# A change to a kernel

A Trainium2 kernel in raw Bass. Each change is traced through the code before it is run; then its result is given, and at the end why.

## The inputs

From the reference program:

~~~python
kernel_name = 'mk_recurrent_d2_jaxref_r8_4e01af'
~~~

The reference program's inputs, by name, type and shape:

~~~text
L0_attn_x: float32 [4, 1024, 128]
L0_attn_W_in: float32 [512, 128]
L0_attn_conv_w: float32 [256, 1, 4]
L0_attn_conv_b: float32 [256]
L0_attn_W_x: float32 [32, 256]
L0_attn_W_dt: float32 [256, 256]
L0_attn_b_dt: float32 [256]
L0_attn_A_log: float32 [16]
L0_attn_D_param: float32 [256]
L0_attn_W_out: float32 [128, 256]
L0_attn_ln_g: float32 [256]
L0_attn_ln_b: float32 [256]
L0_ffn_wg: float32 [128, 8]
L0_ffn_W: float32 [8, 128, 128]
L0_ffn_b: float32 [8, 128]
L1_attn_Wq: float32 [128, 128]
L1_attn_bq: float32 [128]
L1_attn_Wk: float32 [128, 128]
L1_attn_bk: float32 [128]
L1_attn_Wv: float32 [128, 128]
L1_attn_bv: float32 [128]
L1_attn_Wo: float32 [128, 128]
L1_attn_bo: float32 [128]
L1_ffn_gate_w: float32 [128, 8]
L1_ffn_w1: float32 [8, 128, 512]
L1_ffn_w2: float32 [8, 512, 128]
~~~

## The kernel

This version passes the check below. Parts that the changes do not touch are left out, as marked.

~~~python
from contextlib import ExitStack
import numpy as np
import concourse.bass as bass
from concourse import mybir
F32 = mybir.dt.float32
BF16 = mybir.dt.bfloat16
I32 = mybir.dt.int32
ALU = mybir.AluOpType
ACT = mybir.ActivationFunctionType
AX_X = mybir.AxisListType.X
P = 128
B, T, D = 4, 1024, 128
NBLK = T // P
HALF = T // 2
DI, NH2 = 256, 2
NS = 16
TAPS = 4
E = 8
CAP0 = B * T // E
K1 = 2 * T // E
H, HD = 16, 8
HG = 4
HID = 512
EPS = 1e-5
PARTS = 96
LOWEST = float(np.finfo(np.float32).min)
ONE_BITS = 29
def mixed_layers(nc, t, out):
    with ExitStack() as ctx:
        def sb(name, shape, dt=F32, stack=ctx):
            return stack.enter_context(nc.sbuf_tensor(name, shape, dt))
        def sem(name):
            return ctx.enter_context(nc.semaphore(name))
        ps = ctx.enter_context(nc.psum_tensor("ps", [P, 8, HALF], F32))
        def banks(b, n, parts=P):
            return ps[0:parts, b:b + n, :].rearrange("p b c -> p (b c)")
# ... lines 37 to 41 left out
        ident = sb("ident", [P, P])
# ... lines 43 to 45 left out
        pick = sb("pick", [PARTS, 2 * NS, P], BF16)
# ... lines 47 to 52 left out
        gate1 = sb("gate1", [P, B, NBLK, E])
# ... lines 54 to 86 left out
        bc = sb0("bc", [PARTS, T], BF16)
        mid = sb0("mid", [PARTS, T], BF16)
        rest = sb0("rest", [PARTS, T])
# ... lines 90 to 101 left out
        gate0 = sb0("gate0", [P, NBLK, PARTS])
        gateT = sb0("gateT", [E, T])
        gparts = sb0("gparts", [PARTS, T], BF16)
# ... lines 105 to 107 left out
        cos = sb("cos", [P, T])
        sin = sb("sin", [P, T])
        w_qk = sb("w_qk", [P, 4, P])
        b_qk = sb("b_qk", [P, 5])
# ... lines 112 to 114 left out
        xT = sb("xT", [P, T])
        q_op = sb("q_op", [PARTS, H, T], BF16)
        k_op = sb("k_op", [PARTS, H, T], BF16)
# ... lines 118 to 123 stand in the diff
        o_T = sb("o_T", [P, T])
        rsum = sb("rsum", [P, NBLK, HG])
        att = sb("att", [P, NBLK, P])
        attT = sb("attT", [P, T])
        s1T = sb("s1T", [P, T])
        w1 = [sb(f"w1_{i}", [P, HID]) for i in range(2)]
        w2 = [sb(f"w2_{i}", [P, HID // P, D]) for i in range(2)]
        acc_bf = sb("acc_bf", [P, T], BF16)
        silu_bf = sb("silu_bf", [P, T], BF16)
        gpad = sb("gpad", [P, NBLK, PARTS])
        gparts1 = sb("gparts1", [PARTS, T], BF16)
# ... lines 135 to 137 left out
        step = sb("step", [P, B, E], I32)
        over_thr = sb("over_thr", [P, B, NBLK, E], BF16)
        at_thr = sb("at_thr", [P, B, NBLK, E], BF16)
# ... lines 141 to 157 stand in the diff
        def S(name):
            if name not in sems:
                sems[name] = sem(name)
            return sems[name]
        loads = [
            (ident[:], t["ident"]), (before_tok[:], t["before_tok"]), (pick[:], t["pick"]),
# ... lines 164 to 170 left out
        loads1 = [
            (cos[:], t["cos"]), (sin[:], t["sin"]), (w_qk[:], t["w_qk"]), (b_qk[:], t["b_qk"]), (w_v[:], t["w_v"]),
            (b_v[:], t["b_v"].partition_broadcast(P)), (w_o[:], t["w_o"]),
# ... lines 174 to 180 stand in the diff
        conv_b, b_dt, ln_g, ln_b, d_par = (chan[:, i, :] for i in range(5))
        def alone(engine):
            engine.sem_inc(S("passed"), 1)
        block = ctx.enter_context(nc.Block())
        @block.sync
        def _(sp):
            for b in range(B):
                sp.dma_start(x_all[:, b], t["x"][b].rearrange("(k p) d -> p k d", p=P)).then_inc(S("x_loaded"), 16)
            for dst, src in loads:
                sp.dma_start(dst, src).then_inc(S("w_loaded"), 16)
            sp.wait_ge(S("probs_ready"), 2 * B)
            for dst, src in loads1:
                sp.dma_start(dst, src).then_inc(S("w1_loaded"), 16)
            def store_parts(b, i):
                sp.wait_ge(S("qk_parts_ready"), 2 * b + i + 1)
# ... lines 196 to 220 stand in the diff
        @block.gpsimd
        def _(pool):
            pool.wait_ge(S("w_loaded"), N_LOADS)
            for k in range(TAPS):
                i = nc.gpsimd.tensor_tensor(w_tap[:, k, :], w_in[:, 0:DI], tap_b[:, k, :], ALU.mult)
            i.then_inc(S("taps_ready"), 1)
            pool.sem_inc(S("hc_ready"), 2)
            def times_c(i, n):
# ... lines 229 to 231 left out
                nc.gpsimd.tensor_tensor(hc[i][:, 1], hs[i][:, 1], c_sb[i][:], ALU.mult).then_inc(S("hc_ready"), 1)
            with pool.Fori(0, B) as b:
                pool.wait_ge(S("u1_ready"), b + 1)
                nc.gpsimd.tensor_tensor(hc[0][:], hs[1][:], dA[0][:], ALU.subtract).then_inc(S("lost_ready"), 1)
                with pool.Fori(0, NS // 2) as s2:
# ... lines 237 to 239 left out
        def _(act):
# ... lines 241 to 243 left out
            act.sem_inc(S("c_ready"), 1)
            act.wait_ge(S("setup"), 1)
            def decay(i, s, n):
                act.wait_ge(S("scanned"), n + 1)
                act.wait_ge(S("dt_seen"), 1)
                A(dA[i][:, :, 1:], dt_[:, :, 1:], ACT.Exp, scale=a_neg[:, bass.ds(s, 1)]).then_inc(S("decay_ready"), 1)
            def keep_c(i, n):
                act.wait_ge(S("c_ps"), n + 1)
                act.wait_ge(S("hc_ready"), n + 1)
                A(c_sb[i][:], banks(2, 2), ACT.Copy).then_inc(S("c_ready"), 1)
            with act.Fori(0, B) as b:
# ... lines 255 to 257 left out
                A(xnT[:, TAPS - 1:], banks(0, 2), ACT.Copy).then_inc(S("xnT_ready"), 1)
                act.wait_ge(S("z_ps"), b + 1)
                A(zs[:].rearrange("p h t -> p (h t)"), banks(2, 4), ACT.Silu).then_inc(S("zs_ready"), 1)
                act.wait_ge(S("conv_ps"), 2 * b + 1)
                A(xc[:, 1, :], banks(6, 2), ACT.Silu, bias=conv_b[:, 1:2]).then_inc(S("xc_ready"), 1)
                act.wait_ge(S("conv_ps"), 2 * b + 2)
                A(xc[:, 0, :], banks(0, 2), ACT.Silu, bias=conv_b[:, 0:1]).then_inc(S("xc_ready"), 1)
# ... lines 265 to 267 left out
                for h in range(NH2):
                    A(dt_[:, h, :], banks(2 + 2 * h, 2), ACT.Abs, bias=b_dt[:, h:h + 1]).then_inc(S("abs_ready"), 1)
                act.wait_ge(S("bc_ps"), b + 1)
                A(bc[:], banks(0, 2, PARTS), ACT.Copy).then_inc(S("part1"), 1)
# ... lines 272 to 276 left out
                A(bc[32:64, :], rest[32:64, :], ACT.Copy)
                A(mid[64:96, :], rest[64:96, :], ACT.Copy).then_inc(S("part2"), 1)
                act.wait_ge(S("gateT_ps"), b + 1)
                A(gateT[:], banks(0, 2, E), ACT.Copy)
                A(gparts[:], banks(0, 2, PARTS), ACT.Copy).then_inc(S("part1"), 1)
                act.wait_ge(S("rest_ready"), 2 * b + 2)
                A(gparts[32:64, :], rest[32:64, :], ACT.Copy)
                A(mid[64:96, :], rest[64:96, :], ACT.Copy).then_inc(S("part2"), 1)
                act.wait_ge(S("ffn_done"), b * E + E + 2)
                A(s_gT[:], banks(6, 2), ACT.Silu).then_inc(S("s_g_ready"), 1)
                act.wait_ge(S("dt_ready"), b + 1)
                with act.Fori(0, NS // 2) as s2:
# ... lines 289 to 292 left out
                A(hs[0][:].rearrange("p h t -> p (h t)"), banks(4, 4), ACT.Copy).then_inc(S("y_ready"), 1)
# ... lines 294 to 296 left out
                A(c_sb[0][:], banks(2, 2), ACT.Ln, bias=eps_col[:]).then_inc(S("lnvar"), 1)
# ... lines 298 to 306 left out
                A(xnT[:, TAPS - 1:], banks(0, 2), ACT.Copy).then_inc(S("xnT_ready"), 1)
                act.wait_ge(S("lg_ready"), 2 * b + 2)
                A(ex[:], lg[:], ACT.Exp).then_inc(S("ex_ready"), 1)
            act.sem_inc(S("hid_ready"), 2)
            act.sem_inc(S("gate_sb_ready"), 1)
            act.wait_ge(S("w1_loaded"), N_LOADS1)
# ... lines 313 to 328 stand in the diff
                A(top_parts[:, 1, :], top_rest[:], ACT.Copy).then_inc(S("top_part2"), 1)
                def exps(i, m):
                    act.wait_ge(S("pv_done"), m + 1)
                    for j in range(HG):
                        act.wait_ge(S("sT_ps"), m * HG + j + 1)
                        A(big[i][:, j, :], banks(2 * TILE[i * HG + j], 2), ACT.Exp, scale=HD ** -0.5).then_inc(S("exp_done"), 1)
                def keep_o(ng):
                    act.wait_ge(S("pv_done"), ng * 8 + 8 + 2)
                    A(o_T[:], banks(6, 2), ACT.Copy).then_inc(S("o_ready"), 1)
                def exp_group(g, first=False):
# ... lines 339 to 343 left out
                    with act.Fori(1, NBLK // 2) as k2:
# ... lines 345 to 347 left out
                with act.Fori(1, H // HG) as g:
                    exp_group(g)
                keep_o(b * 4 + 3)
                act.wait_ge(S("attT_ps"), b + 1)
# ... lines 352 to 376 stand in the diff
            V.memset(eps_col[:], EPS)
            V.memset(ones_bf[:], 1.0)
            V.memset(zeros_bf[:], 0.0)
# ... lines 380 to 384 left out
            V.tensor_scalar(a_neg[:], a_exp[:], -1.0, None, ALU.mult).then_inc(S("setup"), 1)
            dve.sem_inc(S("scanned"), 2)
            dve.sem_inc(S("b_used"), 1)
            dve.sem_inc(S("c_used"), 1)
            dve.sem_inc(S("parts_ready"), 1)
            dve.sem_inc(S("dt_seen"), 1)
            dve.wait_ge(S("x_loaded"), 16 * B)
            dve.wait_ge(S("w_loaded"), N_LOADS)
            def norm(b, n):
# ... lines 394 to 397 left out
                alone(dve)
# ... lines 399 to 404 left out
                for k in range(NBLK):
                    i = V.tensor_scalar(xn[:, k, :], x_all[:, b, k, :], mv[:, k, 0:1], rstd[:, k:k + 1],
                                        ALU.subtract, ALU.mult)
                i.then_inc(S("xn_ready"), 1)
            def router(b, n, bank, result):
                logits = ps[:, bank, 0:NBLK * E].rearrange("p (k e) -> p k e", e=E)
                dve.wait_ge(S("lg_ps"), n + 1)
                V.tensor_reduce(m8[:], logits, AX_X, ALU.max).then_inc(S("m8_ready"), 1)
                dve.wait_ge(S("m8_ready"), n + 1)
                V.tensor_tensor(lg[:], logits, over(m8[:], 2, E), ALU.subtract).then_inc(S("lg_ready"), 1)
                dve.wait_ge(S("ex_ready"), n + 1)
                V.tensor_reduce(s8[:], ex[:], AX_X, ALU.add).then_inc(S("s8_ready"), 1)
# ... lines 417 to 419 left out
                V.tensor_tensor(result, ex[:], over(r8[:], 2, E), ALU.mult).then_inc(S("probs_ready"), 1)
                dve.wait_ge(S("probs_ready"), n + 1)
            def remainders(parts, n):
                dve.wait_ge(S("part1"), n + 1)
                dve.wait_ge(S("parts_ready"), n + 1)
                V.tensor_tensor(rest[:], banks(0, 2, PARTS), parts[:], ALU.subtract).then_inc(S("rest_ready"), 1)
                dve.wait_ge(S("rest_ready"), n + 1)
                dve.wait_ge(S("part2"), n + 1)
                V.tensor_tensor(parts[64:96, :], rest[64:96, :], mid[64:96, :], ALU.subtract).then_inc(S("parts_ready"), 1)
            def times_c(i, n):
# ... lines 430 to 432 left out
                V.tensor_tensor(hc[i][:, 0], hs[i][:, 0], banks(2, 2), ALU.mult).then_inc(S("c_used"), 1)
            def scan_step(i, n, first=False):
# ... lines 435 to 437 left out
                V.tensor_tensor(hs[i][:], dtx[:], over(banks(0, 2), 1, NH2), ALU.mult).then_inc(S("b_used"), 1)
# ... lines 439 to 443 left out
                V.tensor_tensor_scan(h, dA[i][:].rearrange("p h t -> p (h t)"), h, 0.0,
                                     ALU.mult, ALU.add).then_inc(S("scanned"), 1)
            with dve.Fori(0, B) as b:
                norm(b, 2 * b)
                router(b, 2 * b, 0, probs0[:])
                V.tensor_reduce(pmax[:], probs0[:], AX_X, ALU.max).then_inc(S("pmax_ready"), 1)
# ... lines 450 to 452 left out
                V.tensor_tensor(eqw[:], eqw[:], over(rank_w[:], 1, NBLK), ALU.mult).then_inc(S("eqw_ready"), 1)
                dve.wait_ge(S("eqw_ready"), b + 1)
                V.tensor_reduce(first[:], eqw[:], AX_X, ALU.max).then_inc(S("first_ready"), 1)
# ... lines 456 to 459 left out
                V.tensor_tensor(pos[:], ps[:, 6, 0:NBLK * E].rearrange("p (k e) -> p k e", e=E),
                                over(taken[:], 1, NBLK), ALU.add).then_inc(S("pos_ready"), 1)
                dve.wait_ge(S("pos_ready"), b + 1)
                dve.wait_ge(S("choice_f32_ready"), b + 1)
                V.scalar_tensor_tensor(kept[:], pos[:], float(CAP0), choice[:], ALU.is_lt, ALU.mult).then_inc(S("kept_ready"), 1)
# ... lines 465 to 475 left out
                V.tensor_scalar(hs[1][:], dA[0][:], 1.0, -1.0, ALU.add, ALU.add).then_inc(S("u1_ready"), 1)
                remainders(gparts, 2 * b + 1)
                dve.wait_ge(S("ln_ready"), b + 1)
                V.tensor_tensor(hs[0][:], hs[0][:], dA[1][:], ALU.add).then_inc(S("relu_ln_ready"), 1)
# ... lines 480 to 483 left out
                V.tensor_tensor(dt_[:], hs[0][:], hc[0][:], ALU.subtract).then_inc(S("dt_ready"), 1)
                dve.wait_ge(S("dt_ready"), b + 1)
                V.tensor_tensor(dtx[:], dt_[:], xc[:], ALU.mult).then_inc(S("dtx_ready"), 1)
                for e in range(E):
                    dve.wait_ge(S("gate_ps"), b * E + e + 1)
                    dve.wait_ge(S("ffn_done"), b * E + e + 1)
                    V.tensor_tensor(xg[e % 2][:], xnT[:, TAPS - 1:], banks(2 + 2 * (e % 2), 2), ALU.mult).then_inc(S("xg_ready"), 1)
                scan_step(0, b * NS, first=True)
                scan_step(1, b * NS + 1)
                with dve.Fori(1, NS // 2) as s2:
# ... lines 494 to 497 left out
                V.tensor_tensor(hs[1][:], hs[0][:], over(banks(0, 2), 1, NH2), ALU.subtract).then_inc(S("yc_ready"), 1)
                dve.wait_ge(S("yc_ready"), b + 1)
                dve.wait_ge(S("yrstd_ready"), b + 1)
                V.tensor_tensor(hc[0][:], hs[1][:], over(c_sb[1][:], 1, NH2), ALU.mult).then_inc(S("yn_ready"), 1)
                dve.wait_ge(S("yg_ready"), b + 1)
                for h in range(NH2):
                    i = V.scalar_tensor_tensor(hc[0][:, h, :], xc[:, h, :], d_par[:, h:h + 1], hc[1][:, h, :], ALU.mult, ALU.add)
                i.then_inc(S("yd_ready"), 1)
                dve.wait_ge(S("yd_ready"), b + 1)
                V.tensor_tensor(hc[1][:], hc[0][:], zs[:], ALU.mult).then_inc(S("mix_ready"), 1)
                dve.wait_ge(S("s0_ps"), b + 1)
                V.tensor_tensor(c_sb[0][:], s_gT[:], banks(0, 2), ALU.mult).then_inc(S("sg_ready"), 1)
                dve.wait_ge(S("sgT_ps"), b + 1)
                V.tensor_tensor(x_all[:, b].rearrange("p k d -> p (k d)"), x_all[:, b].rearrange("p k d -> p (k d)"),
                                banks(2, 2), ALU.add).then_inc(S("x1_ready"), 1)
                dve.wait_ge(S("x1_ready"), b + 1)
                alone(dve)
# ... lines 515 to 518 left out
            dve.wait_ge(S("probs_ready"), 2 * B)
            V.memset(thr[:], 0)
            V.memset(bit[:], 1 << ONE_BITS)
            V.memset(gpad[:], 0.0)
# ... lines 523 to 531 stand in the diff
            with dve.Fori(0, ONE_BITS + 1) as i:
                dve.wait_ge(S("thr_step"), i + 1)
                V.tensor_tensor(cand[:], thr[:], bit[:], ALU.bitwise_or).then_inc(S("cand_ready"), 1)
# ... lines 535 to 537 left out
                V.scalar_tensor_tensor(step[:], ps[:, 0, 0:B * E].rearrange("p (b e) -> p b e", e=E), float(K1), bit[:],
                                       ALU.is_ge, ALU.mult).then_inc(S("step_ready"), 1)
# ... lines 540 to 546 left out
            V.tensor_scalar(need[:], ps[:, 0, 0:B * E].rearrange("p (b e) -> p b e", e=E), -1.0, float(K1),
                            ALU.mult, ALU.add).then_inc(S("need_ready"), 1)
# ... lines 549 to 552 left out
            V.tensor_tensor(picked[:], picked[:], at_thr[:], ALU.mult).then_inc(S("need_ready"), 1)
            dve.wait_ge(S("need_ready"), 3)
            V.tensor_tensor(picked[:], picked[:], over_thr[:], ALU.add).then_inc(S("need_ready"), 1)
            dve.wait_ge(S("need_ready"), 4)
            V.tensor_tensor(gate1[:], picked[:], probs[:], ALU.mult).then_inc(S("need_ready"), 1)
            dve.wait_ge(S("need_ready"), 5)
# ... lines 559 to 594 stand in the diff
                dve.wait_ge(S("top_part2"), b + 1)
                V.tensor_tensor(top_parts[:, 2, :], top_rest[:], top_parts[:, 1, :], ALU.subtract).then_inc(S("top_parts_ready"), 1)
                dve.wait_ge(S("v_ready"), b + 1)
                def group_v(g):
                    dve.wait_ge(S("pv_done"), (b * 4 + g) * 8 + 2)
                    V.tensor_scalar(v_grp[:, :, :, 0:HD],
                                    v_tok[:, :, bass.ds(g * HG * HD, HG * HD)].rearrange("p k (j d) -> p k j d", j=HG),
                                    1.0, None, ALU.mult).then_inc(S("v_grp_ready"), 1)
                def divide(g):
                    ng = b * 4 + g
                    dve.wait_ge(S("o_ps"), ng + 1)
                    o = banks(6, 2).rearrange("p (k j c) -> p k j c", k=NBLK, j=HG)
                    V.reciprocal(rsum[:], o[:, :, :, HD]).then_inc(S("rsum_ready"), 1)
                    dve.wait_ge(S("rsum_ready"), ng + 1)
                    V.tensor_tensor(att[:, :, bass.ds(g * HG * HD, HG * HD)].rearrange("p k (j d) -> p k j d", j=HG),
                                    o[:, :, :, 0:HD], over(rsum[:], 3, HD), ALU.mult).then_inc(S("att_ready"), 1)
                group_v(0)
                with dve.Fori(1, H // HG) as g:
# ... lines 613 to 640 stand in the diff
                dve.wait_ge(S("sg1_ps"), b + 1)
                xb = x_all[:, b].rearrange("p k d -> p (k d)")
                V.tensor_tensor(xb, xb, banks(0, 2), ALU.add).then_inc(S("out_ready"), 1)
        @block.tensor
        def _(pe):
            M = nc.tensor.matmul
# ... lines 647 to 649 left out
            pe.sem_inc(S("summed"), 2)
            pe.sem_inc(S("ffn_done"), 2)
            cols = [slice(c * HALF, (c + 1) * HALF) for c in range(2)]
            def turn(src, bank):
                for k in range(NBLK):
                    i = nc.tensor.transpose(ps[:, bank + k // 4, (k % 4) * P:(k % 4 + 1) * P], src(k), ident[:])
                return i
            def logits(wg, bank):
                for k in range(NBLK):
                    i = M(ps[:, bank, k * E:(k + 1) * E], xnT[:, TAPS - 1 + k * P:TAPS - 1 + (k + 1) * P], wg[:],
                          start=True, stop=True)
                i.then_inc(S("lg_ps"), 1)
            def spread(s, bank, done):
                for c in range(2):
                    i = M(ps[:, bank + c, :], pick[:, s, :], bc[:, cols[c]], start=True, stop=True)
# ... lines 665 to 672 left out
            def sum_states(i, n):
                pe.wait_ge(S("hc_ready"), n + 3)
                pe.wait_ge(S("c_used"), n + 2)
                for h in range(NH2):
                    for c in range(2):
                        m = M(ps[:, 4 + 2 * h + c, :], ident[:], hc[i][:, h, cols[c]], start=False, stop=False,
# ... lines 679 to 784 left out
            def count(what, bank):
                for k in range(NBLK):
                    i = M(ps[:, bank, 0:B * E].rearrange("p (b e) -> p b e", e=E), ones_bf[:], what[:, :, k, :],
                          start=(k == 0), stop=(k == NBLK - 1))
                return i
            with pe.Fori(0, ONE_BITS + 1) as i:
# ... lines 791 to 795 left out
            M(ranks, before_tok[:], at_thr[:], start=True, stop=False, skip_group_check=True)
            for k in range(1, NBLK):
                i = M(ranks[:, :, k:, :], ones_bf[:], at_thr[:, :, 0:NBLK - k, :], start=False, stop=(k == NBLK - 1),
# ... lines 799 to 803 left out
            pe.sem_inc(S("pv_done"), 2)
            pe.sem_inc(S("exp_done"), EXP_AHEAD)
            pe.sem_inc(S("hid_used"), HID_AHEAD)
            with pe.Fori(0, B) as b:
                pe.wait_ge(S("xT_ready"), b + 1)
                for i in range(2):
                    for j in range(2):
                        for c in range(2):
                            m = M(ps[:, 4 * i + 2 * j + c, :], w_qk[:, 2 * i + j, :], xT[:, cols[c]], start=True, stop=True)
                    m.then_inc(S("qk_ps"), 1)
                pe.wait_ge(S("halves_ready"), 2 * b + 1)
# ... lines 815 to 832 stand in the diff
                    i = k % 2
                    for j in range(HG):
                        n = ((b * 4 + g) * 8 + k) * HG + j
                        pe.wait_ge(S("exp_done"), n + 1 - LAG[i * HG + j] + EXP_AHEAD)
                        for c in range(2):
                            m = M(ps[:, 2 * TILE[i * HG + j] + c, :], k_op[:, g * HG + j, k * P:(k + 1) * P],
                                  q_op[:, g * HG + j, cols[c]], start=True, stop=True)
                        m.then_inc(S("sT_ps"), 1)
                def sum_values(g, k):
                    pe.wait_ge(S("exp_done"), ((b * 4 + g) * 8 + k) * HG + HG + EXP_AHEAD)
                    for c in range(2):
                        for j in range(HG):
                            m = M(ps[32 * j:32 * j + 32, 6 + c, :], v_grp[:, k, j, :], big[k % 2][:, j, cols[c]],
                                  start=False, stop=False, skip_group_check=True)
                    m.then_inc(S("pv_done"), 1)
                def turn_o(g):
                    pe.wait_ge(S("o_ready"), b * 4 + g + 1)
                    turn(lambda k: o_T[:, k * P:(k + 1) * P], 6).then_inc(S("o_ps"), 1)
                    pe.wait_ge(S("att_ready"), b * 4 + g + 1)
                def score_group(g, first=False):
# ... lines 853 to 859 left out
                    for c in range(2):
                        M(ps[:, 6 + c, :], zeros_bf[:, 0:P], zeros_bf[:], start=True, stop=False, skip_group_check=True)
# ... lines 862 to 866 left out
                with pe.Fori(1, H // HG) as g:
                    score_group(g)
                sum_values(H // HG - 1, NBLK - 1)
                turn_o(H // HG - 1)
                pe.wait_ge(S("exp_done"), (b + 1) * P + EXP_AHEAD)
                turn(lambda k: att[:, k, :], 0).then_inc(S("attT_ps"), 1)
                pe.wait_ge(S("attT_ready"), b + 1)
# ... lines 874 to 915 stand in the diff
    inv = (np.float32(1.0) / np.float32(10000.0) ** (np.arange(0, HD, 2, dtype=np.float32) / np.float32(HD)))
    angle = np.arange(T, dtype=np.float32)[None, :] * inv[:, None].astype(np.float32)
    angle = np.tile(np.concatenate([angle, angle]), (H, 1)).astype(np.float32)
    sign = np.where(np.arange(P) % 2 == 0, -1.0, 1.0).astype(np.float32)[:, None]
    return {"cos": np.cos(angle), "sin": sign * np.sin(angle)}
def host_constants():
    i = np.arange(P)
    bf = mybir.dt.np(BF16)
    pick = np.zeros((PARTS, 2 * NS, P), np.float32)
    for s in range(2 * NS):
        for g in range(3):
            pick[32 * g + s, s, :] = 1.0
    return {
        "ident": np.eye(P, dtype=np.float32),
        "before_tok": (i[:, None] < i[None, :]).astype(bf),
        "pick": pick.astype(bf),
        **rotary_tables(),
        "q_tail": np.zeros((PARTS - 72, H, T), bf),
        "k_tail": np.concatenate([-np.ones((3, H, T), bf), np.zeros((PARTS - 75, H, T), bf)]),
# ... lines 935 to 977 left out
~~~

## The check

Each version is built for the chip and then run in the instruction-level simulator with its race detector on. The run must end, and the outputs must be finite and agree with the reference within bounds. A version can fail by a data race, a semaphore race, a deadlock, NaN or inf, wrong values, a read of memory that it has not written, or a refusal by the build. The simulator fills memory that was never written with NaN and refuses most reads of bytes that still belong to an earlier tile. The race detector takes semaphore waits and drains, with what follows from them, as order. Queue order serves between TensorE's matmuls and transposes, except in the row-tile case below; on another engine it does not order a compute instruction's write after an earlier compute instruction's read, whatever the distance. It also counts as data races, when nothing orders them, two engines on one PSUM bank and 32-partition quadrant, reads included; two matmuls from different row tiles of one tiling mode into one bank and quadrant; and two Pool instructions in which different Q7 cores both read or both write the same 16 partitions, the cores being counted from each operand's start partition. A wait on an engine's compute instruction covers its earlier compute instructions. Most reads of SBUF or PSUM bytes last written under another tensor's name are refused, padding included.

## Change 1, to the kernel above

~~~diff
--- before.py
+++ after.py
@@ -118,6 +118,7 @@
         big = [sb(f"big{i}", [P, HG, T]) for i in range(2)]
         v_tok = sb("v_tok", [P, NBLK, P])
         v_grp = sb("v_grp", [P, NBLK, HG, 32])
+        top_half = sb("top_half", [P, H * NBLK, 2])
         top = sb("top", [P, H * NBLK])
         top_parts = sb("top_parts", [P, 3, P], BF16)
         top_rest = sb("top_rest", [P, P])
@@ -141,17 +142,15 @@
         need = sb("need", [P, B, E])
         picked = sb("picked", [P, B, NBLK, E])
         flat = [t_[:].rearrange("p h t -> p (h t)") for t_ in big]
-        rot = [[flat[i][:, j * T:(j + 1) * T] for j in range(2)] for i in range(2)]
-        qk_parts = [flat[i][:, 2 * T:2 * T + 3 * T // 2].bitcast(BF16).rearrange("p (j t) -> p j t", j=3)
-                    for i in range(2)]
+        rot = [flat[0][:, j * T:(j + 1) * T] for j in range(2)]
+        qk_parts = [f[:, n:n + 3 * T // 2].bitcast(BF16).rearrange("p (j t) -> p j t", j=3)
+                    for f, n in ((flat[0], 2 * T), (flat[1], 0))]
+        hid = [flat[1][:, 3 * HALF + j * HALF:3 * HALF + (j + 1) * HALF] for j in range(4)]
+        weighted = flat[1][:, 7 * HALF:8 * HALF]
+        gate_sb = [o_T[:, j * HALF:(j + 1) * HALF] for j in range(2)]
+        grest = s1T[0:PARTS, :]
+        gmid = att[0:PARTS].rearrange("p k c -> p (k c)").bitcast(BF16)[:, 0:T]
         acc = attT
-        hid = [flat[0][:, j * T:(j + 1) * T] for j in range(4)]
-        gate_sb = [flat[1][:, j * T:(j + 1) * T] for j in range(2)]
-        grest = flat[1][0:PARTS, 2 * T:3 * T]
-        gmid = flat[1][0:PARTS, 3 * T:3 * T + T // 2].bitcast(BF16)
-        weighted = flat[1][:, 3 * T + HALF:4 * T]
-        top_run = [flat[i][:, 0:T].rearrange("p (k t) -> p k t", k=2) for i in range(2)]
-        half_sb = [flat[i][:, 7 * HALF:8 * HALF] for i in range(2)]
         parts_dram = nc.dram_tensor("parts_dram", (2, 3, P, T), BF16, kind="Internal").ap()
         top_dram = nc.dram_tensor("top_dram", (3, H * NBLK, P), BF16, kind="Internal").ap()
         sems = {}
@@ -174,7 +173,7 @@
             (q_op[72:PARTS], t["q_tail"]), (k_op[72:PARTS], t["k_tail"]),
         ]
         N_LOADS1 = 16 * len(loads1)
-        HID_AHEAD = 8
+        HID_AHEAD = 16
         EXP_AHEAD = 5
         TILE = (0, 1, 2, 0, 1, 2, 0, 1)
         LAG = (2, 2, 5, 3, 3, 3, 3, 3)
@@ -196,25 +195,27 @@
                 sp.dma_start(parts_dram[i].rearrange("j p t -> p j t"), qk_parts[i]).then_inc(S("parts_stored"), 16)
             with sp.Fori(0, B) as b:
                 sp.wait_ge(S("pv_done"), b * 32 + 2)
-                sp.dma_start(q_op[72:75], t["q_tail"][0:3]).then_inc(S("ops_loaded"), 16)
+                sp.dma_start(q_op[72:75], t["q_tail"][0:3]).then_inc(S("ops_loaded0"), 16)
                 store_parts(b, 0)
                 store_parts(b, 1)
                 sp.wait_ge(S("parts_stored"), 32 * b + 32)
-                for i in range(3):
-                    for j in range(3):
-                        r = (3 * i + j) * HD
-                        sp.dma_start(q_op[r:r + HD], parts_dram[0, i].rearrange("(h d) t -> d h t", d=HD)).then_inc(S("ops_loaded"), 16)
-                        sp.dma_start(k_op[r:r + HD], parts_dram[1, j].rearrange("(h d) t -> d h t", d=HD)).then_inc(S("ops_loaded"), 16)
+                for h0 in (0, H // 2):
+                    hh = slice(h0, h0 + H // 2)
+                    for i in range(3):
+                        for j in range(3):
+                            r = (3 * i + j) * HD
+                            sp.dma_start(q_op[r:r + HD, hh], parts_dram[0, i].rearrange("(h d) t -> d h t", d=HD)[:, hh]).then_inc(S(f"ops_loaded{h0}"), 16)
+                            sp.dma_start(k_op[r:r + HD, hh], parts_dram[1, j].rearrange("(h d) t -> d h t", d=HD)[:, hh]).then_inc(S(f"ops_loaded{h0}"), 16)
+                with sp.Fori(0, E // 2) as e2:
+                    for i in range(2):
+                        e = e2 * 2 + i
+                        sp.wait_ge(S("hid_used"), 8 * (b * E + e) - 8 + HID_AHEAD)
+                        sp.dma_start(w1[i][:], t["w1"][e]).then_inc(S(f"expert_loaded{i}"), 16)
+                        sp.dma_start(w2[i][:], t["w2"][e].rearrange("(m p) d -> p m d", p=P)).then_inc(S(f"expert_loaded{i}"), 16)
                 sp.wait_ge(S("top_parts_ready"), b + 1)
                 sp.dma_start(top_dram.rearrange("j r q -> r j q"), top_parts[:]).then_inc(S("top_stored"), 16)
                 sp.wait_ge(S("top_stored"), 16 * b + 16)
                 sp.dma_start(q_op[72:75], top_dram.rearrange("j (h k) q -> j h (k q)", h=H)).then_inc(S("top_loaded"), 16)
-                with sp.Fori(0, E // 2) as e2:
-                    for i in range(2):
-                        e = e2 * 2 + i
-                        sp.wait_ge(S("hid_used"), 4 * (b * E + e) - 4 + HID_AHEAD)
-                        sp.dma_start(w1[i][:], t["w1"][e]).then_inc(S(f"expert_loaded{i}"), 16)
-                        sp.dma_start(w2[i][:], t["w2"][e].rearrange("(m p) d -> p m d", p=P)).then_inc(S(f"expert_loaded{i}"), 16)
                 sp.wait_ge(S("out_ready"), b + 1)
                 sp.dma_start(out[b].rearrange("(k p) d -> p k d", p=P), x_all[:, b]).then_inc(S("stored"), 16)
             sp.wait_ge(S("stored"), 16 * B)
@@ -313,16 +314,30 @@
             with act.Fori(0, B) as b:
                 for i in range(2):
                     act.wait_ge(S("rot_ready"), 2 * b + i + 1)
-                    A(qk_parts[i][:, 0, :], rot[i][0], ACT.Copy).then_inc(S("qk_part1"), 1)
-                for i in range(2):
+                    A(qk_parts[i][:, 0, :], rot[0], ACT.Copy).then_inc(S("qk_part1"), 1)
                     act.wait_ge(S("qk_rest"), 2 * b + i + 1)
-                    A(qk_parts[i][:, 1, :], rot[i][1], ACT.Copy).then_inc(S("qk_part2"), 1)
-                with act.Fori(0, H) as h:
-                    for k in range(NBLK):
-                        n = b * P + h * NBLK + k
-                        act.wait_ge(S("s_ps"), n + 1)
-                        act.wait_ge(S("top_done"), n + 3)
-                        A(half_sb[k % 2], ps[:, 2 * (k % 4) + 1, :], ACT.Copy).then_inc(S("s_half"), 1)
+                    A(qk_parts[i][:, 1, :], rot[1], ACT.Copy).then_inc(S("qk_part2"), 1)
+                act.wait_ge(S("gpadT_ps"), b + 1)
+                A(gparts1[:], banks(4, 2, PARTS), ACT.Copy).then_inc(S("gpart1"), 1)
+                act.wait_ge(S("grest_ready"), b + 1)
+                A(gparts1[32:64, :], grest[32:64, :], ACT.Copy)
+                A(gmid[64:96, :], grest[64:96, :], ACT.Copy).then_inc(S("gpart2"), 1)
+                def expert(n):
+                    for c in range(2):
+                        act.wait_ge(S("gate1_ps"), 2 * n + c + 1)
+                        act.wait_ge(S("acc_done"), 2 * n + c + 1)
+                        A(gate_sb[c], ps[:, 5, :], ACT.Copy).then_inc(S("gate_sb_ready"), 1)
+                        for q in range(4):
+                            u = 8 * n + 4 * c + q
+                            act.wait_ge(S("hid_ps"), u + 1)
+                            act.wait_ge(S("hid_used"), u - 3 + HID_AHEAD)
+                            A(hid[q], ps[:, 3 + q % 2, :], ACT.Gelu_apprx_tanh).then_inc(S("hid_ready"), 1)
+                with act.Fori(0, E) as e:
+                    expert(b * E + e)
+                act.wait_ge(S("acc_done"), 2 * E * b + 2 * E + 2)
+                A(acc_bf[:], acc[:], ACT.Copy).then_inc(S("acc_bf_ready"), 1)
+                act.wait_ge(S("acc_bf_ready"), b + 1)
+                A(silu_bf[:], acc_bf[:], ACT.Silu).then_inc(S("silu_ready"), 1)
                 act.wait_ge(S("top_ps"), b + 1)
                 A(top_parts[:, 0, :], ps[:, 0, 0:P], ACT.Copy).then_inc(S("top_part1"), 1)
                 act.wait_ge(S("top_rest_ready"), b + 1)
@@ -352,25 +367,6 @@
                 A(attT[:], banks(0, 2), ACT.Copy).then_inc(S("attT_ready"), 1)
                 act.wait_ge(S("s1_ps"), b + 1)
                 A(s1T[:], banks(2, 2), ACT.Identity, bias=b_qk[:, 4:5]).then_inc(S("s1_ready"), 1)
-                act.wait_ge(S("gpadT_ps"), b + 1)
-                A(gparts1[:], banks(0, 2, PARTS), ACT.Copy).then_inc(S("gpart1"), 1)
-                act.wait_ge(S("grest_ready"), b + 1)
-                A(gparts1[32:64, :], grest[32:64, :], ACT.Copy)
-                A(gmid[64:96, :], grest[64:96, :], ACT.Copy).then_inc(S("gpart2"), 1)
-                with act.Fori(0, E // 2) as e2:
-                    for i in range(2):
-                        n = b * E + e2 * 2 + i
-                        act.wait_ge(S("gate1_ps"), n + 1)
-                        act.wait_ge(S("acc_done"), 2 * n + 2)
-                        A(gate_sb[i], banks(0, 2), ACT.Copy).then_inc(S("gate_sb_ready"), 1)
-                        for u in range(4):
-                            act.wait_ge(S("hid_ps"), 4 * n + u + 1)
-                            act.wait_ge(S("hid_used"), 4 * n + u - 3 + HID_AHEAD)
-                            A(hid[u], banks(2 + 2 * (u % 2), 2), ACT.Gelu_apprx_tanh).then_inc(S("hid_ready"), 1)
-                act.wait_ge(S("acc_done"), 2 * E * b + 2 * E + 4)
-                A(acc_bf[:], acc[:], ACT.Copy).then_inc(S("acc_bf_ready"), 1)
-                act.wait_ge(S("acc_bf_ready"), b + 1)
-                A(silu_bf[:], acc_bf[:], ACT.Silu).then_inc(S("silu_ready"), 1)
         @block.vector
         def _(dve):
             V = nc.vector
@@ -523,9 +519,8 @@
             V.memset(v_grp[:], 0.0).then_inc(S("setup1"), 1)
             dve.wait_ge(S("setup1"), 1)
             V.memset(v_grp[:, :, :, HD:HD + 1], 1.0).then_inc(S("setup1"), 1)
-            dve.sem_inc(S("top_done"), 4)
-            dve.sem_inc(S("top_out"), 2)
-            dve.sem_inc(S("acc_done"), 4)
+            dve.sem_inc(S("top_done"), 3)
+            dve.sem_inc(S("acc_done"), 2)
             dve.sem_inc(S("thr_step"), 1)
             def by_block(ap):
                 return over(ap, 2, NBLK)
@@ -559,36 +554,59 @@
             dve.wait_ge(S("w1_loaded"), N_LOADS1)
             with dve.Fori(0, B) as b:
                 V.tensor_scalar(xT[:], xn1T_all[:, b, :], 1.0, None, ALU.mult).then_inc(S("xT_ready"), 1)
+                for i in range(3):
+                    j = V.tensor_scalar(gpad[:, :, 32 * i:32 * i + E], gate1[:, b], 1.0, None, ALU.mult)
+                j.then_inc(S("gpad_ready"), 1)
                 for i in range(2):
+                    if i == 1:
+                        dve.wait_ge(S("qk_parts_ready"), 2 * b + 1)
                     dve.wait_ge(S("qk_ps"), 2 * b + i + 1)
-                    V.scalar_tensor_tensor(rot[i][0], banks(4 * i, 2), b_qk[:, 2 * i:2 * i + 1], cos[:], ALU.add, ALU.mult)
-                    V.scalar_tensor_tensor(rot[i][1], banks(4 * i + 2, 2), b_qk[:, 2 * i + 1:2 * i + 2], sin[:],
+                    V.scalar_tensor_tensor(rot[0], banks(4 * i, 2), b_qk[:, 2 * i:2 * i + 1], cos[:], ALU.add, ALU.mult)
+                    V.scalar_tensor_tensor(rot[1], banks(4 * i + 2, 2), b_qk[:, 2 * i + 1:2 * i + 2], sin[:],
                                            ALU.add, ALU.mult).then_inc(S("halves_ready"), 1)
                     dve.wait_ge(S("halves_ready"), 2 * b + i + 1)
-                    V.tensor_tensor(rot[i][0], rot[i][0], rot[i][1], ALU.add).then_inc(S("rot_ready"), 1)
-                for i in range(2):
+                    V.tensor_tensor(rot[0], rot[0], rot[1], ALU.add).then_inc(S("rot_ready"), 1)
                     dve.wait_ge(S("rot_ready"), 2 * b + i + 1)
                     dve.wait_ge(S("qk_part1"), 2 * b + i + 1)
-                    V.tensor_tensor(rot[i][1], rot[i][0], qk_parts[i][:, 0, :], ALU.subtract).then_inc(S("qk_rest"), 1)
-                for i in range(2):
+                    V.tensor_tensor(rot[1], rot[0], qk_parts[i][:, 0, :], ALU.subtract).then_inc(S("qk_rest"), 1)
                     dve.wait_ge(S("qk_rest"), 2 * b + i + 1)
                     dve.wait_ge(S("qk_part2"), 2 * b + i + 1)
-                    V.tensor_tensor(qk_parts[i][:, 2, :], rot[i][1], qk_parts[i][:, 1, :], ALU.subtract).then_inc(S("qk_parts_ready"), 1)
+                    V.tensor_tensor(qk_parts[i][:, 2, :], rot[1], qk_parts[i][:, 1, :], ALU.subtract).then_inc(S("qk_parts_ready"), 1)
                 dve.wait_ge(S("v_ps"), b + 1)
                 V.tensor_tensor(v_tok[:], banks(0, 2).rearrange("p (k c) -> p k c", k=NBLK), over(b_v[:], 1, NBLK),
                                 ALU.add).then_inc(S("v_ready"), 1)
-                with dve.Fori(0, H) as h:
-                    for k in range(NBLK):
-                        n = b * P + h * NBLK + k
-                        dve.wait_ge(S("s_half"), n + 1)
-                        if k % 2 == 0:
-                            dve.wait_ge(S("top_out"), b * 64 + h * 4 + k // 2 + 1)
-                        V.tensor_tensor_scan(top_run[k // 2 % 2][:, k % 2, :], half_sb[k % 2], ps[:, 2 * (k % 4), :], LOWEST,
-                                             ALU.max, ALU.max).then_inc(S("top_done"), 1)
-                        if k % 2:
-                            dve.wait_ge(S("top_done"), n + 5)
-                            V.tensor_scalar(top[:, bass.ds(h * NBLK + k - 1, 2)], top_run[k // 2 % 2][:, :, HALF - 1], 1.0,
-                                            None, ALU.mult).then_inc(S("top_out"), 1)
+                dve.wait_ge(S("gpart1"), b + 1)
+                V.tensor_tensor(grest, banks(4, 2, PARTS), gparts1[:], ALU.subtract).then_inc(S("grest_ready"), 1)
+                dve.wait_ge(S("grest_ready"), b + 1)
+                dve.wait_ge(S("gpart2"), b + 1)
+                V.tensor_tensor(gparts1[64:96, :], grest[64:96, :], gmid[64:96, :], ALU.subtract).then_inc(S("gparts1_ready"), 1)
+                V.memset(acc[:], 0.0).then_inc(S("acc_zero"), 1)
+                dve.wait_ge(S("acc_zero"), b + 1)
+                def head_tops(h, blocks):
+                    for k in blocks:
+                        for c in range(2):
+                            v = (b * H + h) * 2 * NBLK + 2 * k + c
+                            dve.wait_ge(S("s_ps"), v + 1)
+                            V.tensor_reduce(top_half[:, h * NBLK + k, c:c + 1], ps[:, (2 * k + c) % 16 % 3, :], AX_X,
+                                            ALU.max).then_inc(S("top_done"), 1)
+                def weigh(n, c):
+                    cs = slice(c * HALF, (c + 1) * HALF)
+                    dve.wait_ge(S("gate_sb_ready"), 2 * n + c + 2)
+                    dve.wait_ge(S("hid_used"), 8 * n + 4 * c + 4 + HID_AHEAD)
+                    dve.wait_ge(S("acc_done"), 2 * n + c + 2)
+                    V.tensor_tensor(weighted, ps[:, 6 + c, :], gate_sb[c], ALU.mult).then_inc(S("weighted_ready"), 1)
+                    dve.wait_ge(S("weighted_ready"), 2 * n + c + 1)
+                    V.tensor_tensor(acc[:, cs], acc[:, cs], weighted, ALU.add).then_inc(S("acc_done"), 1)
+                for c in range(2):
+                    weigh(b * E, c)
+                with dve.Fori(1, E) as e:
+                    for c in range(2):
+                        head_tops(2 * e - 2 + c, range(NBLK))
+                        weigh(b * E + e, c)
+                for h in (H - 2, H - 1):
+                    head_tops(h, range(NBLK))
+                dve.wait_ge(S("top_done"), (b + 1) * 2 * P + 3)
+                V.tensor_reduce(top[:], top_half[:], AX_X, ALU.max).then_inc(S("top_ready"), 1)
                 dve.wait_ge(S("top_part1"), b + 1)
                 V.tensor_tensor(top_rest[:], ps[:, 0, 0:P], top_parts[:, 0, :], ALU.subtract).then_inc(S("top_rest_ready"), 1)
                 dve.wait_ge(S("top_rest_ready"), b + 1)
@@ -613,28 +631,6 @@
                     group_v(g)
                     divide(g - 1)
                 divide(3)
-                for i in range(3):
-                    j = V.tensor_scalar(gpad[:, :, 32 * i:32 * i + E], gate1[:, b], 1.0, None, ALU.mult)
-                j.then_inc(S("gpad_ready"), 1)
-                dve.wait_ge(S("gpart1"), b + 1)
-                V.tensor_tensor(grest, banks(0, 2, PARTS), gparts1[:], ALU.subtract).then_inc(S("grest_ready"), 1)
-                dve.wait_ge(S("grest_ready"), b + 1)
-                dve.wait_ge(S("gpart2"), b + 1)
-                V.tensor_tensor(gparts1[64:96, :], grest[64:96, :], gmid[64:96, :], ALU.subtract).then_inc(S("gparts1_ready"), 1)
-                V.memset(acc[:], 0.0).then_inc(S("acc_zero"), 1)
-                dve.wait_ge(S("acc_zero"), b + 1)
-                alone(dve)
-                with dve.Fori(0, E // 2) as e2:
-                    for i in range(2):
-                        n = b * E + e2 * 2 + i
-                        dve.wait_ge(S("gate_sb_ready"), n + 2)
-                        for c in range(2):
-                            cs = slice(c * HALF, (c + 1) * HALF)
-                            dve.wait_ge(S("hid_used"), 4 * n + 2 * c + 2 + HID_AHEAD)
-                            dve.wait_ge(S("acc_done"), 2 * n + c + 4)
-                            V.tensor_tensor(weighted, ps[:, 6 + c, :], gate_sb[i][:, cs], ALU.mult).then_inc(S("weighted_ready"), 1)
-                            dve.wait_ge(S("weighted_ready"), 2 * n + c + 1)
-                            V.tensor_tensor(acc[:, cs], acc[:, cs], weighted, ALU.add).then_inc(S("acc_done"), 1)
                 dve.wait_ge(S("silu_ready"), b + 1)
                 dve.wait_ge(S("s1_ready"), b + 1)
                 V.tensor_tensor(o_T[:], s1T[:], silu_bf[:], ALU.mult).then_inc(S("sg1_ready"), 1)
@@ -815,18 +811,61 @@
                 for k in range(NBLK):
                     m = M(ps[:, k // 4, (k % 4) * P:(k % 4 + 1) * P], xT[:, k * P:(k + 1) * P], w_v[:], start=True, stop=True)
                 m.then_inc(S("v_ps"), 1)
-                pe.wait_ge(S("ops_loaded"), 16 * 19 * (b + 1))
+                pe.wait_ge(S("gpad_ready"), b + 1)
+                pe.wait_ge(S("halves_ready"), 2 * b + 2)
+                for k in range(NBLK):
+                    m = nc.tensor.transpose(ps[0:PARTS, 4 + k // 4, (k % 4) * P:(k % 4 + 1) * P], gpad[:, k, :], ident[:])
+                m.then_inc(S("gpadT_ps"), 1)
+                pe.wait_ge(S("gparts1_ready"), b + 1)
+                def score(h, v):
+                    k, c = v // 2, v % 2
+                    pe.wait_ge(S("top_done"), (b * H + h) * 2 * NBLK + v + 1)
+                    M(ps[:, v % 16 % 3, :], q_op[:, h, k * P:(k + 1) * P], k_op[:, h, cols[c]],
+                      start=True, stop=True).then_inc(S("s_ps"), 1)
+                def expert(e, i, heads=None):
+                    n = b * E + e
+                    pe.wait_ge(S(f"expert_loaded{i}"), 32 * (b * 4 + (e - i) // 2 + 1) if isinstance(e, int)
+                               else b * 128 + (e - i) * 16 + 32)
+                    for c in range(2):
+                        pe.wait_ge(S("gate_sb_ready"), 2 * n + c + 1)
+                        M(ps[:, 5, :], pick[:, e, :], gparts1[:, cols[c]], start=True, stop=True).then_inc(S("gate1_ps"), 1)
+                        scores_left = iter(range(2 * NBLK))
+                        def fill():
+                            if heads is not None:
+                                for _ in range(2):
+                                    score(heads + c, next(scores_left))
+                        def up(q):
+                            pe.wait_ge(S("hid_ready"), 8 * n + 4 * c + q + 1)
+                            M(ps[:, 3 + q % 2, :], w1[i][:, q * P:(q + 1) * P], xT[:, cols[c]],
+                              start=True, stop=True).then_inc(S("hid_ps"), 1)
+                            fill()
+                        def down(q):
+                            pe.wait_ge(S("hid_ready"), 8 * n + 4 * c + q + 3)
+                            if q == 0:
+                                pe.wait_ge(S("acc_done"), 2 * n + c + 1)
+                            M(ps[:, 6 + c, :], w2[i][:, q, :], hid[q], start=(q == 0), stop=(q == 3)).then_inc(S("hid_used"), 1)
+                            fill()
+                        up(0)
+                        up(1)
+                        down(0)
+                        up(2)
+                        down(1)
+                        up(3)
+                        down(2)
+                        down(3)
+                expert(0, 0)
+                pe.wait_ge(S("ops_loaded0"), 16 * 19 * (b + 1))
+                pe.wait_ge(S(f"ops_loaded{H // 2}"), 16 * 18 * (b + 1))
                 pe.wait_ge(S("v_ready"), b + 1)
-                pe.wait_ge(S("halves_ready"), 2 * b + 2)
-                alone(pe)
-                with pe.Fori(0, H) as h:
-                    for k in range(NBLK):
-                        pe.wait_ge(S("top_done"), b * P + h * NBLK + k + 1)
-                        for c in range(2):
-                            m = M(ps[:, 2 * (k % 4) + c, :], q_op[:, h, k * P:(k + 1) * P], k_op[:, h, cols[c]],
-                                  start=True, stop=True)
-                        m.then_inc(S("s_ps"), 1)
-                pe.wait_ge(S("top_out"), b * 64 + 64 + 2)
+                with pe.Fori(0, E // 2 - 1) as e2:
+                    for i in (1, 0):
+                        e = e2 * 2 + 2 - i
+                        expert(e, i, heads=2 * e - 2)
+                expert(E - 1, 1, heads=2 * E - 4)
+                for h in (H - 2, H - 1):
+                    for v in range(2 * NBLK):
+                        score(h, v)
+                pe.wait_ge(S("top_ready"), b + 1)
                 nc.tensor.transpose(ps[:, 0, 0:P], top[:], ident[:]).then_inc(S("top_ps"), 1)
                 pe.wait_ge(S("top_loaded"), 16 * b + 16)
                 def scores(g, k):
@@ -874,42 +913,6 @@
                 for c in range(2):
                     m = M(ps[:, 2 + c, :], w_o[:], attT[:, cols[c]], start=True, stop=True)
                 m.then_inc(S("s1_ps"), 1)
-                pe.wait_ge(S("gpad_ready"), b + 1)
-                for k in range(NBLK):
-                    m = nc.tensor.transpose(ps[0:PARTS, k // 4, (k % 4) * P:(k % 4 + 1) * P], gpad[:, k, :], ident[:])
-                m.then_inc(S("gpadT_ps"), 1)
-                pe.wait_ge(S("gparts1_ready"), b + 1)
-                pe.wait_ge(S("s1_ready"), b + 1)
-                alone(pe)
-                with pe.Fori(0, E // 2) as e2:
-                    n2 = b * E + e2 * 2
-                    def hidden(i, u):
-                        pe.wait_ge(S("hid_ready"), 4 * (n2 + i) + u + 1 - 2 + 2)
-                        for q in range(2):
-                            m = M(ps[:, 2 + 2 * (u % 2) + q, :], w1[i][:, (2 * (u % 2) + q) * P:(2 * (u % 2) + q + 1) * P],
-                                  xT[:, cols[u // 2]], start=True, stop=True)
-                        m.then_inc(S("hid_ps"), 1)
-                    def down(i, u):
-                        pe.wait_ge(S("hid_ready"), 4 * (n2 + i) + u + 1 + 2)
-                        if u % 2 == 0:
-                            pe.wait_ge(S("acc_done"), 2 * (n2 + i) + u // 2 + 3)
-                        for q in range(2):
-                            m = M(ps[:, 6 + u // 2, :], w2[i][:, 2 * (u % 2) + q, :], hid[u][:, cols[q]],
-                                  start=(u % 2 == 0 and q == 0), stop=(u % 2 == 1 and q == 1))
-                        m.then_inc(S("hid_used"), 1)
-                    for i in range(2):
-                        pe.wait_ge(S("gate_sb_ready"), n2 + i + 1)
-                        for c in range(2):
-                            m = M(ps[:, c, :], pick[:, e2 * 2 + i, :], gparts1[:, cols[c]], start=True, stop=True)
-                        m.then_inc(S("gate1_ps"), 1)
-                        pe.wait_ge(S(f"expert_loaded{i}"), 32 * (b * 4 + e2 + 1))
-                        hidden(i, 0)
-                        if i:
-                            down(0, 3)
-                        for u in range(1, 4):
-                            hidden(i, u)
-                            down(i, u - 1)
-                    down(1, 3)
                 pe.wait_ge(S("sg1_ready"), b + 1)
                 turn(lambda k: o_T[:, k * P:(k + 1) * P], 0).then_inc(S("sg1_ps"), 1)
 def rotary_tables():
~~~

### Trace

Step 1, the hunks in order.
- Buffers: `top_half` [P,128,2] F32 is added (1 KiB per partition).
- Overlays: `rot` becomes one pair in flat[0][0:2T]. `qk_parts` sit at flat[0][2T:3.5T] and flat[1][0:1.5T]. `hid` is four HALF tiles at flat[1][3·HALF:7·HALF], `weighted` the last HALF. `gate_sb` lies in `o_T`, `grest` in `s1T`, `gmid` in `att`; `acc` stays in `attT`.
- Constant: `HID_AHEAD` 8 to 16.
- SP: q/k loads split by head half onto `ops_loaded0` and `ops_loaded8`; expert loads move ahead of the `top` store.
- ACT: the half copies go; the gate split, experts and silu move ahead of attention.
- ACT tail: the old expert code goes.
- DVE presets: `top_done` 3, `acc_done` 2, `top_out` gone.
- DVE body: gpad first, rotations serial, `head_tops` interleaved with `weigh`.
- DVE tail: old weighing removed.
- PE: gpad transposes, `score`, `expert`, filled scores in banks 0-2, up in 3-4, gate in 5, down in 6-7.
- PE tail: old expert code removed.

Step 2, overlays in flat. 1.5T is 3·HALF, so `qk_parts[1]` ends where `hid[0]` begins; `hid` ends at 7·HALF, where `weighted` begins; 8·HALF is the tile's end. No overlap. All are views of big0 and big1, so the names agree.

Step 3, one `rot` pair for two rounds. For i=1 the DVE overwrites rot[0] after `dve.wait_ge(S("qk_parts_ready"), 2 * b + 1)`. That DVE instruction itself followed waits on `qk_part1` and `qk_part2`, so both ACT reads are finished. Closed by those waits.

Step 4, borrowed tiles. Does `gate_sb` in `o_T` clobber the last batch's `o_T` while PE turns it? ACT waits `gate1_ps`, incremented by a PE matmul issued after that turn; a wait covers earlier PE instructions. `grest` over `s1T`: the DVE read feeding `sg1_ready` precedes PE's turn and DVE's `sg1_ps` wait. `gmid` in `att`: ACT writes partitions 64-95 before DVE reads them, behind `gpart2`, and PE's reading of `att` finished before `attT_ps`. `acc` in `attT` is copied to `acc_bf` before ACT refills `attT` in attention.

Step 5, expert semaphores. `hid_used` gets one increment per `down`, eight per expert, with 16 preset.
- ACT for u waits `u - 3 + HID_AHEAD`, meaning downs 0..u-4 done, the last user of hid[q].
- PE `up` waits `hid_ready` at u+1 with preset 2, so copies 0..u-2 are done, the last readers of bank 3+q%2.
- `down(0)` waits `acc_done` 2n+c+1 with preset 2, so weigh 2n+c-2 is done: the previous reader of bank 6+c.
- `weigh` waits `8 * n + 4 * c + 4 + HID_AHEAD`, all four downs of its half.
- ACT's gate copy waits the same `acc_done` count, so gate_sb[c]'s last reader is done. These agree.

Step 6, expert loads. For i=1, e2=0: e=1, the threshold is 128b + 0 + 32, slot 1's first pair. For i=0, e2=0: e=2, 128b+32+32=64, slot 0's second pair. Expert 7: 32·(4b+4). SP's wait `8 * (b * E + e) - 8 + HID_AHEAD` leaves experts up to n-2 done before their slot is overwritten. Since PE passed its wait for that slot before those downs, no later load can fill its count. `ops_loaded0` counts 19 transfers and `ops_loaded8` 18, matching 16·19 and 16·18.

Step 7, head coverage. PE: e=1 takes heads 0,1; e=4 takes 6,7; e=7 takes 12,13 (`2 * E - 4`); then 14,15. Each half calls `fill` eight times, two scores each, 16 in all. DVE's `head_tops(2 * e - 2 + c, ...)` visits the same heads in order. No circular wait shows: DVE's `weigh(e,c)` follows the head that PE issues in the same half, and PE needs only the weigh one place back, whose four downs it has already issued.

Step 8, the score banks. PE:
`pe.wait_ge(S("top_done"), (b * H + h) * 2 * NBLK + v + 1)` then `M(ps[:, v % 16 % 3, :], ...)`.
DVE reads `ps[:, (2 * k + c) % 16 % 3, :]` and increments `top_done`, preset 3. With V = 16·(bH+h)+v, PE's wait means V-2 real increments, so reductions 0..V-3 are done.
- First trips: v=0,1,2 at head 0 wait 1,2,3, met by the preset; banks 0,1,2 are free since `v_ready` and `halves_ready` were awaited.
- v=3: bank 0, needs V=0 reduced; the threshold 4 is one real increment. Agrees.
- v=15: bank 15 % 3 = 0, needs v=12; the wait covers v=12. Agrees.
- Next head, v=0, V=16: bank 0 again. The wait is 17, so 14 real increments, reductions 0..13. Bank 0's last reader is V=15, and it is not covered.

Is the distance of three kept over a head boundary? It is not: 16 leaves remainder 1 by 3, so consecutive scores V=15 and V=16 share bank 0 while the wait protects a distance of three.

Step 9, can another wait cover it? At the turn from head 2e-2 to 2e-1, PE issues `down(3)` of c=0, fills v=14,15, then waits `gate_sb_ready` 2n+2, which needs the ACT copy of (n,0); that needs only weigh (n-1,0). `up(0)` of c=1 needs hid_ready 8n+5, ACT work only. The `acc_done` wait of `down(0)` comes after v=0 has issued and reaches only weigh (n-1,1). None involves the reduction of v=15 of the head in progress, which DVE does just before weigh (n,0). Between heads 14 and 15 nothing stands at all: `score(14,15)` is followed directly by `score(15,0)`, whose wait leaves reductions 14 and 15 of head 14 open.

So TensorE may write bank 0 on all quadrants while VectorE still has to read, or is reading, v=15 there. PSUM on the Trainium skill: a TensorE write and a VectorE read on one bank and quadrant at once raise a collision and give wrong reads. DVE's `s_ps` wait orders its read after the first write only, not before the second.

Step 10, remaining places. `top` is reduced after `top_done` at (b+1)·256+3, all 256 done; `top_ready` gates the transpose into bank 0. gpadT in banks 4-5 waits `halves_ready` 2b+2, and bank 5's next write waits `gparts1_ready`. Operand forms ([P,512] reduced to [P,1]; a register index inside `top_half`) look legal. The removed `alone` calls touch `passed`, for which no wait is printed.

Step 11, weighing. Overlays, expert counts and loads hold. The bank rotation breaks at every head boundary, with no ordering wait between the reduction of v=15 and the matmul of the next v=0; the missing order exists on every schedule and is met at head 0 to head 1 of the first batch. Wrong maxima could also follow, but the detector should report the PSUM race first. The forecast is a data race on bank 0.

Verdict before the run: it fails with a data race (chance of passing: 4 in 100).

### Result

The version failed with a data race.

~~~text
PsumBankConflict: PSUM bank conflict (core 0): DVE READ(ps) and the earlier PE WRITE(ps) both use PSUM bank 0, partitions 0-31, and nothing orders them: the earlier instruction is PE instruction #1422 and engine DVE is only synchronized with PE instructions through #1419.
Prior Instruction I-2582 :  PE Matmult out=[dt.float32@ps_set:[[4096, 128], [1, 512]]] in=[dt.bfloat16@k_op_set:R[PE_tmp_2578][[16384, 96], [1, 512]], dt.bfloat16@q_op_set:R[PE_tmp_2580][[16384, 96], [1, 128]]] start_tensor_calc=True stop_tensor_calc=True tile_size=(128, 128) tile_position=(0, 0)  update:S[s_ps]++1
Current Instruction I-1389 : DVE TensorReduce out=[dt.float32@top_half_set:R[DVE_tmp_1394][[256, 128], [1, 1]]] in=[dt.float32@ps_set:[[4096, 128], [1, 512]]] op=AluOpType.max axis=AxisListType.X  update:S[top_done]++1
~~~

## Trying a fix

Step 8 found this fault: DVE `TensorReduce` of v=15 reads bank 0, synchronized with PE through #1419, the v=15 matmul; PE #1422 is the next head's v=0. That head-opening wait must cover all earlier reductions, threshold +3 with preset 3. Later scores keep +1.

~~~diff
--- before.py
+++ after.py
@@ -820,5 +820,5 @@
                 def score(h, v):
                     k, c = v // 2, v % 2
-                    pe.wait_ge(S("top_done"), (b * H + h) * 2 * NBLK + v + 1)
+                    pe.wait_ge(S("top_done"), (b * H + h) * 2 * NBLK + v + (1 if v else 3))
                     M(ps[:, v % 16 % 3, :], q_op[:, h, k * P:(k + 1) * P], k_op[:, h, cols[c]],
                       start=True, stop=True).then_inc(S("s_ps"), 1)
~~~

At v=0 the wait now covers the previous head's v=15; v=1 and v=2 reuse banks last read at v=13 and v=14, already covered. No cycle appears: the previous head's reductions need only its scores and the preceding weigh, whose four downs are already issued. The first head is met by preset 3. The remaining risk is a fault hidden behind this early race, in the overlays, the waits before loops or later batches. Chance of passing: 85 in 100.

The patched version passed the check.

The pass confirms that the head-opening wait closes the race and deadlocks nothing in the simulator; the patched version was not run on a chip. It cures the fault without excess order: bank 0's next write needs exactly the reduction of v=15. It gives up the overlap between a head's last reduction and the next head's first score. The bank index, in both `score` and `head_tops`, is another place to mend.

## Why change 1 failed

The deciding rule is that a rotation may restart only where its period divides the trip, or where the wait at the seam covers the shorter reuse distance. Here 16 scores per head run over three banks, so V=15 and V=16 share bank 0 while the wait leaves reductions 14 and 15 open.

Before the change, `2 * (k % 4)` rotated four bank pairs over eight blocks. The preset of 4 proved distance four, and the rotation closed evenly at every head.

A chip could be harmed: the PSUM page of the Trainium skill says a TensorE write and a VectorE read on one bank and quadrant at once collide, and the read returns wrong data.

The trace in hindsight. The forecast was right. Step 8 decided it, and step 9 rightly ruled out the other waits.

Step 6's "128b+32+32=64" holds only for b=0; the threshold is 128b+64, and its conclusion stands. Step 11 is false where it says "The bank rotation breaks at every head boundary, with no ordering wait". The order is missing at the 15 boundaries inside a batch. From head 15 to the next batch's head 0, `pe.wait_ge(S("top_ready"), b + 1)` orders the write after all reductions.

Step 10's `alone` remark rested on left-out lines. The patched version's pass settles the overlays and expert counts for the simulator only.

To carry over. When a loop rotates buffers by an index that restarts each trip, check whether the trip's count is a multiple of the rotation; if not, recount the reuse distance at the seam against what the wait proves.
